# A change to a kernel

A Trainium2 kernel in raw Bass. Each change is traced through the code before it is run; then its result is given, and at the end why.

## The inputs

From the reference program:

~~~python
kernel_name = 'mk_gnn_resnorm_d1_gnn_r32_6c48cc'
~~~

The reference program's inputs, by name, type and shape:

~~~text
x: float32 [3125, 128]
src: int32 [100000]
dst: int32 [100000]
L0_gnn_Wq: float32 [2, 128, 128]
L0_gnn_bq: float32 [2, 128]
L0_gnn_Wk: float32 [2, 128, 128]
L0_gnn_bk: float32 [2, 128]
L0_gnn_Wv: float32 [2, 128, 128]
L0_gnn_bv: float32 [2, 128]
L0_gnn_Wo: float32 [2, 128, 128]
L0_gnn_bo: float32 [2, 128]
L0_gnn_Wpos: float32 [2, 128, 128]
L0_gnn_bpos: float32 [2, 128]
L0_gnn_Wdeg: float32 [2, 1, 128]
L0_gnn_bdeg: float32 [2, 128]
L0_gnn_ln1_g: float32 [2, 128]
L0_gnn_ln1_b: float32 [2, 128]
L0_gnn_ln2_g: float32 [2, 128]
L0_gnn_ln2_b: float32 [2, 128]
L0_gnn_W1: float32 [2, 128, 512]
L0_gnn_b1: float32 [2, 512]
L0_gnn_W2: float32 [2, 512, 128]
L0_gnn_b2: float32 [2, 128]
~~~

## The kernel

This version passes the check below. Parts that the changes do not touch are left out, as marked.

~~~python
import numpy as np
import concourse.bass as bass
from concourse import mybir
from contextlib import ExitStack
F32 = mybir.dt.float32
BF16 = mybir.dt.bfloat16
I32 = mybir.dt.int32
ALU = mybir.AluOpType
ACT = mybir.ActivationFunctionType
AX = mybir.AxisListType
N, E, D, H, L, FF = 3125, 100000, 128, 8, 2, 512
HD = D // H
P = 128
NT = -(-N // P)
NLAST = N - (NT - 1) * P
GC = 8
GE = GC * P
NG = -(-E // GE)
ELAST = E - (NG - 1) * GE
LAST_CHUNKS = -(-ELAST // P)
MW = D + H
SLOTS = 4
UN = 5
NU = NT // UN
FC = FF // P
LO = 64
HI = -(-N // LO)
HB = 28
NHB = NG * GC // HB
FOLD_AT = 3
CLOSING_ACT = 2
RESIDUAL_AT = {2: 3, 4: 2}
EPS = 1e-5
CLIP = 50.0
SCALE = float(HD) ** 0.5
MEAN_DEG = (E + N) / N
TOFF = 32
MAXPAIRS = NG * NT
WORD_BITS = 12
WORD = 1 << WORD_BITS
# ... lines 41 to 43 left out
def gnn_program(nc, x_d, src_d, dst_d, W, out_d):
    ctx = ExitStack()
    with ctx:
        def sb(name, shape, dt=F32):
            return ctx.enter_context(nc.sbuf_tensor(name, shape, dt))
        def sem(name):
            return ctx.enter_context(nc.semaphore(name))
        def spread(ap, axis, n):
            new = ap.unsqueeze(axis)
            shape = list(new.shape)
            shape[axis] = n
            return new.broadcast_to(shape)
        def sems(name, n=L):
            return [sem(f"{name}{i}") for i in range(n)]
        x = sb("x", [P, NT, D])
        qkv = sb("qkv", [P, NT, 3 * D])
        q_parts = sb("q_parts", [P, NT, 3 * D], BF16)
        acc = sb("acc", [P, NT, MW])
        x_first = qkv[:, :, 0:D]
        kv = sb("kv", [P, SLOTS, GC, 2 * D])
        dst_hi = sb("dst_hi", [NG, GE], BF16)
        dst_lo = sb("dst_lo", [NG, GE], BF16)
        dst_col = sb("dst_col", [P, GC, NG])
        src_idx = sb("src_idx", [P, GC, NG], I32)
        idx = sb("idx", [P, SLOTS, GC], I32)
        pair_tab = sb("pair_tab", [1, NG + 2], I32)
        dist = sb("dist", [P, GE], BF16)
        hotT = sb("hotT", [P, 2, GE], BF16)
        hot = sb("hot", [P, 2, GC, P])
        prod = sb("prod", [P, GE])
        dots = sb("dots", [P, GC * H])
        not_nan = sb("not_nan", [P, GC * H])
        clipped = sb("clipped", [P, GC * H])
        att = sb("att", [P, GC * H])
        msg = sb("msg", [P, 2, GC, MW])
        pick = sb("pick", [NG, 2, P], BF16)
        ident = sb("ident", [P, P])
        ones = sb("ones", [P, P])
        zeros = sb("zeros", [P, 512], BF16)
        below = sb("below", [NG, NG])
        node_row = sb("node_row", [P, NT * P])
        neg_node = sb("neg_node", [P, NT])
        is_node = sb("is_node", [P, NT])
        eps_col = sb("eps_col", [P, 1])
        wfold = sb("wfold", [P, L, 3 * D])
# ... lines 89 to 120 left out
        def row_buf(k, dt=F32):
            return kv_flat[0:NG, k * GE:(k + 1) * GE].bitcast(dt) if dt != F32 else kv_flat[0:NG, k * GE:(k + 1) * GE]
        src_i, dst_i, src_f, dst_f, tmp_f = row_buf(0, I32), row_buf(1, I32), row_buf(2), row_buf(3), row_buf(4)
        tmp_i = row_buf(5, I32)
        tmp_j = row_buf(6, I32)
# ... lines 126 to 133 left out
        EC = NG * GC
        def carve(at, a, b):
            return qf[:, at:at + a * b].rearrange("p (a b) -> p a b", b=b)
        hot_lo = [carve(i * LO * HB, LO, HB) for i in range(2)]
        hot_hi = [carve(2 * LO * HB + i * HI * HB, HI, HB) for i in range(2)]
        AT = 2 * (LO + HI) * HB
# ... lines 140 to 145 left out
        src_ci = qkv_flat[:, 2000:2000 + EC].bitcast(I32)
        lo_i = qkv_flat[:, 3000:3000 + EC].bitcast(I32)
        hi_i = qkv_flat[:, 4000:4000 + EC].bitcast(I32)
        self_dots, self_ok, self_clip, self_scores = (
            hot[:, 0, :, :].rearrange("p c n -> p (c n)")[:, k * NT * H:(k + 1) * NT * H] for k in range(4))
        hid = kv_flat[:, 0:UN * FF].rearrange("p (u f) -> p u f", u=UN)
        ps = ctx.enter_context(nc.psum_tensor("ps", [P, 8, 512], F32))
        qd = [ps[:, 2 * b:2 * b + 2, :].rearrange("p b n -> p (b n)") for b in range(2)]
        agg = ps[:, 4:6, 0:MW]
        dst_rows = ps[:, 6:8, :].rearrange("p b n -> p (b n)")
        tp = [ps[:, 5 + u % 3, 0:P] for u in range(UN)]
        wide = [ps[:, u, :] for u in range(UN)]
        cnt = ps[0:LO, 4, 0:HI]
        kv_tab = [nc.dram_tensor(f"kv_tab{l}", [NT * P, 2 * D], F32) for l in range(L)]
        rows_clear = sem("rows_clear")
        consts = sem("consts")
        edges_in = sem("edges_in")
        x_clear = sem("x_clear")
        x_in = sem("x_in")
        raw_in = sems("raw_in")
        kept_in = sems("kept_in")
        chain = sem("chain")
        src_rows = sem("src_rows")
        src_T = sem("src_T")
        dst_T = sem("dst_T")
        cols_read = sem("cols_read")
        hot_ready = sem("hot_ready")
        hot_used = sem("hot_used")
        dst_split = sem("dst_split")
        dst_parts = sem("dst_parts")
        ext_steps = sem("ext_steps")
        ext_ready = sem("ext_ready")
        npair_ready = sem("npair_ready")
        pair_ps = sem("pair_ps")
        tab_ready = sem("tab_ready")
        sq_ready = sem("sq_ready")
        sq_sum = sem("sq_sum")
        deg_sd = sem("deg_sd")
        f_pos = sem("f_pos")
# ... lines 185 to 206 left out
        q_rest = sem("q_rest")
        self_prod = sem("self_prod")
        self_dot = sem("self_dot")
        self_mask = sem("self_mask")
        self_att = sem("self_att")
        self_exp = sem("self_exp")
        self_msg = sem("self_msg")
        idx_ready = sems("idx_ready")
        kv_in = [sems(f"kv_in{l}_", SLOTS) for l in range(L)]
        row_ready = sems("row_ready")
        dist_done = sems("dist_done")
        hotT_ready = sems("hotT_ready")
        hotT_used = sems("hotT_used")
        prod_done = sems("prod_done")
        dot_done = sems("dot_done")
        mask_done = sems("mask_done")
        att_done = sems("att_done")
        exp_done = sems("exp_done")
        msg_done = sems("msg_done")
        gathering = sems("gathering")
        hot_done = sems("hot_done")
        agg_done = sems("agg_done")
        evac_done = sems("evac_done")
        rs_done = sem("rs_done")
        bo_added = sems("bo_added")
        b2_added = sems("b2_added")
        picked = sems("picked")
        ag_done = sems("ag_done")
        agT_ps = sems("agT_ps")
        agT_done = sems("agT_done")
        o_ps = sems("o_ps")
        x2_done = sems("x2_done")
        h_ps = sems("h_ps")
        h_done = sems("h_done")
        y_ps = sems("y_ps")
        y_b = sems("y_b")
# ... lines 243 to 249 left out
        NCONST = 11
        RAW_LOADS = 16
        KEPT_LOADS = 4
        def pair_words(eng, base):
            read = {}
            def word(d):
                if d not in read:
                    w = eng.value_load(pair_tab[0:1, bass.ds(base + d + 2, 1)], min_val=0, max_val=MAXPAIRS * WORD + WORD - 1)
                    least = 0 if isinstance(base, int) and base + d < 0 else 1
                    read[d] = (eng.snap((w >> WORD_BITS).with_bounds(min_val=least, max_val=MAXPAIRS)),
                               eng.snap((w & (WORD - 1)).with_bounds(min_val=1, max_val=MAXPAIRS + TOFF)))
                return read[d]
            return word
        def tile_of(eng, pr, shift):
            return eng.snap((pr + TOFF - shift).with_bounds(min_val=0, max_val=NT - 1))
        def after(eng, semaphore, n):
            if not isinstance(n, int) or n > 0:
                eng.wait_ge(semaphore, n)
        def pipelined(eng, *stages):
            def step(s, v):
                for lag, stage in stages:
                    if not isinstance(s, int) or 0 <= s - lag < NT:
                        stage(s - lag, (v - lag) % UN)
            peeled = 1 + -(-max(lag for lag, _ in stages) // UN)
            for s in range(peeled * UN):
                step(s, s % UN)
            with eng.Fori(peeled, NU) as i:
                for v in range(UN):
                    step(UN * i + v, v)
            for s in range(NT, NT + max(lag for lag, _ in stages)):
                step(s, s % UN)
        def straight(eng, *stages):
            for s in range(NT + max(lag for lag, _ in stages)):
                for lag, stage in stages:
                    if 0 <= s - lag < NT:
                        stage(s - lag, (s - lag) % UN)
        def at(t):
            return bass.ds(t, 1)
        @block.sync
        def _(sp):
            sp.wait_ge(rows_clear, 2)
            for rows, d in ((src_i, src_d), (dst_i, dst_d)):
                sp.dma_start(rows[0:NG - 1, :], d[0:(NG - 1) * GE].rearrange("(g e) -> g e", e=GE)).then_inc(edges_in, 16)
                sp.dma_start(rows[NG - 1:NG, 0:ELAST], d[(NG - 1) * GE:E].rearrange("(g e) -> g e", g=1)).then_inc(edges_in, 16)
            sp.dma_start(x[:, 0:NT - 1, :], x_d[0:(NT - 1) * P, :].rearrange("(t p) d -> p t d", p=P)).then_inc(x_in, 16)
            sp.wait_ge(x_clear, 1)
            sp.dma_start(x[0:NLAST, NT - 1, :], x_d[(NT - 1) * P:N, :]).then_inc(x_in, 16)
            for l in range(L):
                after(sp, f_done, l)
                def load(to, what, done=raw_in):
                    sp.dma_start(to, what).then_inc(done[l], 16)
                load(wpos, W["Wpos"][l])
                for n, k in enumerate(("Wq", "Wk", "Wv")):
                    load(wqkv[:, n * D:(n + 1) * D], W[k][l])
                for n, k in enumerate(("ln1_g", "ln1_b", "ln2_g", "ln2_b", "bpos", "bdeg")):
                    load(vecs[:, l, n:n + 1], W[k][l:l + 1, :].rearrange("a p -> p a"))
                load(vecs[:, l, 6:7], W["Wdeg"][l].rearrange("a p -> p a"))
                for n, k in enumerate(("bq", "bk", "bv")):
                    load(bqkv_row[:, n * D:(n + 1) * D], W[k][l:l + 1, :])
                load(w1, W["W1"][l])
                load(b1_row, W["b1"][l:l + 1, :])
            for l in range(L):
                load(wo[:, l, :], W["Wo"][l], kept_in)
                load(w2[:, l, :, :], W["W2"][l].rearrange("(c p) n -> p c n", p=P), kept_in)
                load(bo_bc[:, l, :], W["bo"][l, :].partition_broadcast(P), kept_in)
                load(b2_bc[:, l, :], W["b2"][l, :].partition_broadcast(P), kept_in)
            for l in range(L):
                table = kv_tab[l][:, :].rearrange("(t p) d -> p t d", p=P)
                with sp.Fori(0, NU) as i:
                    sp.wait_ge(qkv_done[l], UN * i + UN)
                    sp.dma_start(table[:, bass.ds(UN * i, UN), :], qkv[:, bass.ds(UN * i, UN), D:3 * D]).then_inc(tab_out[l], 16)
            sp.wait_ge(self_msg, L * NU)
            sp.wait_ge(q_rest, L * NU)
            sp.wait_ge(tab_out[L - 1], 16 * NU)
            sp.dma_start(x_first[:, 0:NT - 1, :], x_d[0:(NT - 1) * P, :].rearrange("(t p) d -> p t d", p=P)).then_inc(first_in, 16)
            sp.dma_start(x_first[0:NLAST, NT - 1, :], x_d[(NT - 1) * P:N, :]).then_inc(first_in, 16)
            with sp.Fori(0, NU - 1) as i:
                sp.wait_ge(fin_z, i + 1)
                sp.wait_ge(fin_z2, i + 1)
                sp.dma_start(out_d[bass.ds(UN * P * i, UN * P), :].rearrange("(t p) d -> p t d", p=P),
                             x[:, bass.ds(UN * i, UN), :]).then_inc(out_done, 16)
            sp.wait_ge(fin_z, NU)
            sp.wait_ge(fin_z2, NU)
            sp.dma_start(out_d[(NT - UN) * P:(NT - 1) * P, :].rearrange("(t p) d -> p t d", p=P),
                         x[:, NT - UN:NT - 1, :]).then_inc(out_done, 16)
            sp.dma_start(out_d[(NT - 1) * P:N, :], x[0:NLAST, NT - 1, :]).then_inc(out_done, 16)
            sp.wait_ge(out_done, 16 * (NU + 1))
        @block.gpsimd
        def _(pool):
            pool.memset(src_i, -1).then_inc(rows_clear, 1)
            pool.memset(dst_i, -1).then_inc(rows_clear, 1)
            pool.memset(x[:, NT - 1, :], 0.0).then_inc(x_clear, 1)
            pool.memset(ident[:, :], 0.0).then_inc(consts, 1)
            pool.wait_ge(consts, 1)
            pool.affine_select(out=ident[:, :], in_=ident[:, :], compare_op=ALU.not_equal, fill=1.0, base=0,
                               pattern=[[-1, P]], channel_multiplier=1).then_inc(consts, 1)
            pool.iota(lo_ref, pattern=[[1, LO], [0, HB]], base=0, channel_multiplier=0,
                      allow_small_or_imprecise_dtypes=True).then_inc(consts, 1)
            pool.iota(hi_ref, pattern=[[1, HI], [0, HB]], base=0, channel_multiplier=0,
                      allow_small_or_imprecise_dtypes=True).then_inc(consts, 1)
            pool.memset(ones[:, :], 1.0).then_inc(consts, 1)
            pool.memset(is_node[:, :], 1.0).then_inc(consts, 1)
            pool.memset(zeros[:, :], 0.0).then_inc(consts, 1)
            pool.wait_ge(consts, 7)
            pool.affine_select(out=is_node[:, :], in_=is_node[:, :], compare_op=ALU.is_ge, fill=0.0, base=N - 1,
                               pattern=[[-P, NT]], channel_multiplier=-1).then_inc(consts, 1)
            pool.affine_select(out=below[:, :], in_=ones[0:NG, 0:NG], compare_op=ALU.is_ge, fill=0.0, base=-1,
                               pattern=[[1, NG]], channel_multiplier=-1).then_inc(consts, 1)
            pool.iota(neg_node[:, :], pattern=[[-P, NT]], base=0, channel_multiplier=-1,
                      allow_small_or_imprecise_dtypes=True).then_inc(consts, 1)
            pool.iota(node_row[:, :], pattern=[[1, NT * P]], base=0, channel_multiplier=0,
                      allow_small_or_imprecise_dtypes=True).then_inc(consts, 1)
            pool.wait_ge(src_rows, 2)
            nc.gpsimd.tensor_scalar(tmp_f, dst_f, 0.0, float(2 * NT * P), ALU.is_lt, ALU.mult).then_inc(ext_steps, 1)
            pool.wait_ge(ext_steps, 1)
            nc.gpsimd.tensor_tensor(tmp_f, tmp_f, dst_f, ALU.add).then_inc(ext_steps, 1)
            for l in range(L):
                pool.wait_ge(raw_in[l], 16 * RAW_LOADS)
                nc.gpsimd.tensor_tensor(pos1, wpos, ident[:, :], ALU.add).then_inc(f_pos, 1)
            for l in range(L):
                pool.wait_ge(kept_in[l], 16 * KEPT_LOADS)
                with pool.Fori(0, NT) as t:
                    pool.wait_ge(z_done[2 * l], t + 1)
                    nc.gpsimd.tensor_tensor(x[:, at(t), :], x[:, at(t), :], bo_bc[:, l, :].unsqueeze(1), ALU.add).then_inc(bo_added[l], 1)
                pool.wait_ge(tab_out[l], 16 * NU)
                def gather(u, i, g, first=False, chunks=GC):
                    pool.wait_ge(idx_ready[l], g + 1)
                    if not first:
                        pool.wait_ge(msg_done[l], g - SLOTS + 1)
                    pool.sem_inc(gathering[l], 1)
                    for c in range(chunks):
                        pool.indirect_dma_start(kv[:, u, c, :], None, kv_tab[l][:, :],
                                                bass.IndirectOffsetOnAxis(ap=idx[:, u, c:c + 1], axis=0)).then_inc(kv_in[l][u], 16)
                for u in range(SLOTS):
                    gather(u, 0, u, first=True)
                with pool.Fori(1, NG // SLOTS) as i:
                    for u in range(SLOTS):
                        gather(u, i, SLOTS * i + u)
                for u in range(NG % SLOTS):
                    gather(u, NG // SLOTS, NG // SLOTS * SLOTS + u, chunks=LAST_CHUNKS if u == NG % SLOTS - 1 else GC)
                with pool.Fori(0, NT) as t:
                    pool.wait_ge(z_done[2 * l + 1], t + 1)
                    nc.gpsimd.tensor_tensor(x[:, at(t), :], x[:, at(t), :], b2_bc[:, l, :].unsqueeze(1), ALU.add).then_inc(b2_added[l], 1)
        @block.scalar
        def _(act):
            links = [0]
            def link(ins):
                links[0] += 1
                ins.then_inc(act_chain, 1)
                act.wait_ge(act_chain, links[0])
            def stats_sd(k):
                act.wait_ge(mv_done, 3 * k + 3)
                nc.scalar.activation(sd[:, :], var[:, :], ACT.Sqrt, bias=eps_col[:, :]).then_inc(sd_done, 1)
            def normalise(k):
                def stage(t, u):
                    after(act, tp_done[k], t - UN + 1)
                    nc.scalar.activation(z[:, u:u + 1, :], x[:, at(t), :], ACT.Identity,
                                         bias=nmr[:, at(t)], scale=rstd[:, at(t)]).then_inc(z_done[k], 1)
                return stage
            act.wait_ge(dst_split, 1)
            nc.scalar.activation(dst_hi[:, :], tmp_i, ACT.Copy, scale=float(P)).then_inc(dst_parts, 1)
            nc.scalar.activation(dst_lo[:, :], tmp_j, ACT.Copy).then_inc(dst_parts, 1)
            stats_sd(0)
            for l in range(L):
                act.wait_ge(f_posT_ps, l + 1)
                nc.scalar.activation(posT, ps[:, 5, 0:P], ACT.Copy).then_inc(f_posT, 1)
                link(nc.scalar.activation(cvec[:, 0:1], ps[:, 5, P:P + 1], ACT.Identity, bias=vecs[:, l, 4:5]))
                link(nc.scalar.activation(cvec[:, 1:2], cvec[:, 0:1], ACT.Identity, bias=vecs[:, l, 5:6]))
                nc.scalar.activation(c_bc, ones[:, :], ACT.Copy, scale=cvec[:, 1:2])
                nc.scalar.activation(wd_bc, ones[:, :], ACT.Copy, scale=vecs[:, l, 6:7]).then_inc(f_cols, 1)
                act.wait_ge(f_w_ps, l + 1)
                nc.scalar.activation(wfold[:, l, :], ps[:, 6, 0:3 * D], ACT.Copy, scale=vecs[:, l, 0:1]).then_inc(f_w, 1)
                nc.scalar.activation(w1g[:, l, :], w1, ACT.Copy, scale=vecs[:, l, 2:3])
                act.wait_ge(f_b_ps, l + 1)
                nc.scalar.activation(bfold[:, l, :], ps[:, 7, 0:3 * D], ACT.Copy)
                nc.scalar.activation(degw[:, l, :], ps[:, 5, 0:3 * D], ACT.Copy)
                nc.scalar.activation(b1f[:, l, :], ps[:, 6, 0:FC], ACT.Copy).then_inc(f_done, 1)
            act.wait_ge(nmr_done, 1)
            for t in range(UN):
                normalise(0)(t, t)
            act.wait_ge(sq_sum, 1)
            nc.scalar.activation(dcol[:, 1:2], ps[:, 7, 0:1], ACT.Sqrt, scale=1.0 / (N - 1)).then_inc(deg_sd, 1)
            for l in range(L):
                if l:
                    stats_sd(2 * l)
                act.wait_ge(nmr_done, 2 * l + 1)
                def copy_zT(t, u):
                    act.wait_ge(tp_done[2 * l], t + 1)
                    after(act, qkv_ps[l], t - UN + 1)
                    nc.scalar.activation(zT[:, u, :], tp[u], ACT.Copy).then_inc(zT_done[2 * l], 1)
                def normalise_next(t, u):
                    if not (l == 0 and isinstance(t, int) and t < UN):
                        normalise(2 * l)(t, u)
                pipelined(act, (0, normalise_next), (1, copy_zT))
                def pick_rows(g):
                    nc.scalar.activation(pick[:, bass.ds(g % 2, 1), :], spread(ident[0:NG, at(g)], 2, P), ACT.Copy).then_inc(picked[l], 1)
                pick_rows(0)
                pick_rows(1)
                with act.Fori(0, NU) as i:
                    tb = bass.ds(UN * i, UN)
                    act.wait_ge(qkv_done[l], UN * i + UN)
                    nc.scalar.activation(q_parts[:, tb, 0:D], qkv[:, tb, 0:D], ACT.Copy).then_inc(q_part[0], 1)
                with act.Fori(0, NU) as i:
                    tb = bass.ds(UN * i, UN)
                    act.wait_ge(q_rest, l * NU + i + 1)
                    nc.scalar.activation(q_parts[:, tb, D:2 * D], acc[:, tb, 0:D], ACT.Copy).then_inc(q_part[1], 1)
                act.sem_inc(hotT_used[l], 2)
                act.sem_inc(hotT_ready[l], 1)
                if l == 0:
                    act.wait_ge(tab_ready, 1)
                def one_hots(word, d, g):
                    a = word(d - 1)[0]
                    b, shift = word(d)
                    act.wait_ge(row_ready[l], g + 1)
                    pick_rows(g + 2)
                    with act.Fori(a, b) as pr:
                        t = tile_of(act, pr, shift)
                        act.wait_ge(hotT_ready[l], pr + 1)
                        nc.scalar.activation(dist[:, :], dst_rows, ACT.Abs, bias=neg_node[:, at(t)]).then_inc(dist_done[l], 1)
                        act.wait_ge(dist_done[l], pr + 1)
                        act.wait_ge(hotT_used[l], pr + 1)
                        nc.scalar.activation(hotT[:, bass.ds(pr % 2, 1), :], dist[:, :], ACT.Relu, bias=1.0, scale=-1.0).then_inc(hotT_ready[l], 1)
                def weights(u, g):
                    act.wait_ge(att_done[l], g + 1)
                    nc.scalar.activation(msg[:, u % 2, :, D:MW], att[:, :].rearrange("p (c h) -> p c h", h=H), ACT.Exp,
                                         scale=1.0 / SCALE).then_inc(exp_done[l], 1)
                word = pair_words(act, 0)
                one_hots(word, 0, 0)
                act.wait_ge(self_att, l + 1)
                nc.scalar.activation(acc[:, :, D:MW], self_scores.rearrange("p (t h) -> p t h", h=H), ACT.Exp,
                                     scale=1.0 / SCALE).then_inc(self_exp, 1)
                one_hots(word, 1, 1)
                with act.Fori(0, NG // SLOTS) as i:
                    word = pair_words(act, SLOTS * i)
                    for u in range(SLOTS):
                        weights(u, SLOTS * i + u)
                        one_hots(word, u + 2, SLOTS * i + u + 2)
                weights(0, NG - 2)
                weights(1, NG - 1)
                def copy_agT(t, u):
                    act.wait_ge(agT_ps[l], t + 1)
                    after(act, o_ps[l], t - UN + 1)
                    nc.scalar.activation(zT[:, u, :], tp[u], ACT.Copy).then_inc(agT_done[l], 1)
                pipelined(act, (0, copy_agT))
                stats_sd(2 * l + 1)
                act.wait_ge(nmr_done, 2 * l + 1 + 1)
                def gelu(t, u):
                    act.wait_ge(h_ps[l], t + 1)
                    after(act, y_ps[l], t - UN + 1)
                    for c in range(FC):
                        last = nc.scalar.activation(hid[:, u, c * P:(c + 1) * P], wide[u][:, c * P:(c + 1) * P], ACT.Gelu,
                                                    bias=b1f[:, l, c:c + 1])
                    last.then_inc(h_done[l], 1)
                pipelined(act, (0, normalise(2 * l + 1)), (2, gelu))
            stats_sd(2 * L)
            act.wait_ge(nmr_done, 2 * L + 1)
            with act.Fori(0, NU) as i:
                for u in range(CLOSING_ACT):
                    t = at(UN * i + u)
                    last = nc.scalar.activation(x[:, t, :], x[:, t, :], ACT.Identity, bias=nmr[:, t], scale=rstd[:, t])
                last.then_inc(fin_z, 1)
        @block.vector
        def _(dve):
            links = [0]
            def link(ins):
                links[0] += 1
                ins.then_inc(chain, 1)
                dve.wait_ge(chain, links[0])
            def tile_stats(k, t):
                nc.vector.bn_stats(stats[:, at(t), :], x[:, at(t), :]).then_inc(st_done[k], 1)
            def variance(k):
                dve.wait_ge(st_done[k], NT)
                nc.vector.tensor_tensor(half_gap[:, :], stats[:, :, 1], stats[:, :, 4], ALU.subtract)
                nc.vector.tensor_tensor(mean2[:, :], stats[:, :, 1], stats[:, :, 4], ALU.add)
                nc.vector.tensor_tensor(sq_dev[:, :], stats[:, :, 2], stats[:, :, 5], ALU.add).then_inc(mv_done, 1)
                dve.wait_ge(mv_done, 3 * k + 1)
                nc.vector.scalar_tensor_tensor(out=gap2[:, :], in0=half_gap[:, :], scalar=0.25, in1=half_gap[:, :],
                                               op0=ALU.mult, op1=ALU.mult).then_inc(mv_done, 1)
                dve.wait_ge(mv_done, 3 * k + 2)
                nc.vector.scalar_tensor_tensor(out=var[:, :], in0=sq_dev[:, :], scalar=1.0 / D, in1=gap2[:, :],
                                               op0=ALU.mult, op1=ALU.add).then_inc(mv_done, 1)
            def scales(k):
                dve.wait_ge(sd_done, k + 1)
                nc.vector.reciprocal(rstd[:, :], sd[:, :]).then_inc(rstd_done, 1)
                dve.wait_ge(rstd_done, k + 1)
                nc.vector.scalar_tensor_tensor(out=nmr[:, :], in0=mean2[:, :], scalar=-0.5, in1=rstd[:, :],
                                               op0=ALU.mult, op1=ALU.mult).then_inc(nmr_done, 1)
            dve.sem_inc(self_dot, 1)
            link(nc.vector.memset(eps_col[:, :], EPS))
            link(nc.vector.memset(dev[:, :], 0.0))
            dve.wait_ge(edges_in, 64)
            nc.vector.tensor_copy(src_f, src_i).then_inc(src_rows, 1)
            nc.vector.tensor_copy(dst_f, dst_i).then_inc(src_rows, 1)
            nc.vector.tensor_single_scalar(tmp_i, dst_i, 7, ALU.arith_shift_right)
            nc.vector.tensor_single_scalar(tmp_j, dst_i, P - 1, ALU.bitwise_and).then_inc(dst_split, 1)
            dve.wait_ge(x_in, 32)
            for t in range(NT):
                tile_stats(0, t)
            variance(0)
            def cols(bank):
                return ps[:, bank:bank + 2, 0:4 * NG]
            dve.wait_ge(src_T, 1)
            link(nc.vector.tensor_copy(src_ci.rearrange("p (b n) -> p b n", b=2), cols(0)))
            link(nc.vector.tensor_single_scalar(lo_i, src_ci, LO - 1, ALU.bitwise_and))
# ... lines 554 to 557 left out
            dve.wait_ge(ext_steps, 2)
            nc.vector.tensor_reduce(ext[:, 0:1], tmp_f, AX.X, ALU.min).then_inc(ext_ready, 1)
            dve.wait_ge(ext_ready, 1)
            link(nc.vector.tensor_copy(ext_i[:, :], ext[:, :]))
# ... lines 562 to 566 left out
            nc.vector.tensor_copy(dst_col[:, :, :].rearrange("p (b c) g -> p b (c g)", b=2), cols(2)).then_inc(cols_read, 1)
            nc.vector.tensor_scalar(src_idx[:, :, :].rearrange("p (b c) g -> p b (c g)", b=2), cols(0), 0.0, None, ALU.max).then_inc(cols_read, 1)
            dve.wait_ge(pair_ps, 1)
            first_ps, count_ps, tile_ps = (ps[0:1, 7, 128 * k:128 * k + NG] for k in (1, 2, 3))
# ... lines 571 to 580 left out
            with dve.Fori(0, NHB // 2) as i:
                for b in range(2):
                    k = 2 * i + b
                    dve.wait_ge(hot_used, k + 1)
                    nc.vector.tensor_tensor(hot_lo[b], lo_ref, spread(src_lo[:, bass.ds(k * HB, HB)], 1, LO), ALU.is_equal)
                    nc.vector.tensor_tensor(hot_hi[b], hi_ref, spread(src_hi[:, bass.ds(k * HB, HB)], 1, HI), ALU.is_equal).then_inc(hot_ready, 1)
            dve.wait_ge(hot_used, NHB + 2)
            dve.wait_ge(consts, NCONST)
# ... lines 589 to 599 left out
            for l in range(L):
# ... lines 601 to 603 left out
                def fetch_idx(u, g):
                    nc.vector.tensor_copy(idx[:, u, :], src_idx[:, :, bass.ds(g, 1)].rearrange("p c o -> p (c o)")).then_inc(idx_ready[l], 1)
                if l == 0:
                    dve.wait_ge(cols_read, 2)
# ... lines 608 to 611 left out
                def add_products(t, u):
                    dve.wait_ge(qkv_ps[l], t + 1)
                    nc.vector.tensor_tensor(qkv[:, at(t), :], qkv[:, at(t), :], wide[u][:, 0:3 * D].unsqueeze(1), ALU.add).then_inc(qkv_done[l], 1)
                def degree_and_bias(t):
                    nc.vector.scalar_tensor_tensor(out=qkv[:, at(t), :], in0=degw[:, l + 1, :].unsqueeze(1), scalar=degn[:, at(t)],
                                                   in1=bfold[:, l + 1, :].unsqueeze(1), op0=ALU.mult, op1=ALU.add).then_inc(qkv_ahead, 1)
                def add_degree(t, u):
                    dve.wait_ge(qkv_ps[l], t + 1)
                    nc.vector.scalar_tensor_tensor(out=qkv[:, at(t), :], in0=degw[:, l, :].unsqueeze(1), scalar=degn[:, at(t)],
                                                   in1=wide[u][:, 0:3 * D].unsqueeze(1), op0=ALU.mult, op1=ALU.add).then_inc(qkv_deg, 1)
                def add_bias(t, u):
                    dve.wait_ge(qkv_deg, t + 1)
                    nc.vector.tensor_tensor(qkv[:, at(t), :], qkv[:, at(t), :], bfold[:, l, :].unsqueeze(1), ALU.add).then_inc(qkv_done[l], 1)
# ... lines 625 to 629 left out
                def blocks():
                    return dve.Fori(0, NU)
                def rest(tb):
                    return acc[:, tb, 0:D]
# ... lines 634 to 662 left out
                def evacuate(end, shift):
                    t = tile_of(dve, end - 1, shift)
                    dve.wait_ge(agg_done[l], end)
                    dve.wait_ge(evac_done[l], end + 1)
                    nc.vector.tensor_tensor(acc[:, at(t), :], acc[:, at(t), :],
                                            agg[:, bass.ds((end + 1) % 2, 1), :], ALU.add).then_inc(evac_done[l], 1)
                def one_hot(u, g, t):
                    nc.vector.tensor_tensor(hot[:, u % 2, :, :], spread(node_row[:, bass.ds(t * P, P)], 1, GC),
                                            dst_col[:, :, at(g)].broadcast_to([P, GC, P]), ALU.is_equal).then_inc(hot_done[l], 1)
                def further_tiles(u, g, a, b, shift):
                    with dve.If(b > a + 1):
                        with dve.Fori(a + 1, b) as pr:
                            dve.wait_ge(agg_done[l], pr)
                            one_hot(u, g, tile_of(dve, pr, shift))
                            evacuate(pr, shift)
# ... lines 678 to 729 left out
                def quotient(t, u):
                    if u == 0:
                        tb = bass.ds(t, UN)
                        nc.vector.tensor_tensor(ag[:, tb, :].rearrange("p t (h d) -> p t h d", d=HD),
                                                acc[:, tb, 0:D].rearrange("p t (h d) -> p t h d", d=HD),
                                                spread(rsum[:, tb, :], 3, HD), ALU.mult).then_inc(ag_done[l], UN)
                def residual(t, u):
                    if u in RESIDUAL_AT:
                        n = RESIDUAL_AT[u]
                        tb = bass.ds(t - n + 1, n)
                        dve.wait_ge(o_ps[l], t + 1)
                        nc.vector.tensor_tensor(x[:, tb, :], x[:, tb, :], ps[:, u - n + 1:u + 1, 0:D], ALU.add).then_inc(x2_done[l], n)
                        dve.wait_ge(x2_done[l], t + 1)
                        for k in range(n):
                            tile_stats(2 * l + 1, t - n + 1 + k)
# ... lines 745 to 747 left out
                def copy_zT(t, u):
                    dve.wait_ge(tp_done[2 * l + 1], t + 1)
                    after(dve, h_ps[l], t - UN + 1)
                    nc.vector.tensor_copy(zT[:, u, :], tp[u]).then_inc(zT_done[2 * l + 1], 1)
                def residual_2(t, u):
                    dve.wait_ge(b2_added[l], t + 1)
                    dve.wait_ge(y_ps[l], t + 1)
                    nc.vector.tensor_tensor(x[:, at(t), :], x[:, at(t), :], wide[u][:, 0:D].unsqueeze(1), ALU.add).then_inc(x3_done[l], 1)
                def residual_first(t, u):
                    dve.wait_ge(x3_done[l], t + 1)
                    nc.vector.tensor_tensor(x[:, at(t), :], x[:, at(t), :], x_first[:, at(t), :], ALU.add).then_inc(fin_add, 1)
                def stats_3(t, u):
                    if l == L - 1:
                        dve.wait_ge(fin_add, t + 1)
                    else:
                        dve.wait_ge(x3_done[l], t + 1)
                    tile_stats(2 * l + 2, t)
# ... lines 765 to 778 left out
        def _(pe):
            MM = nc.tensor.matmul
# ... lines 781 to 783 left out
            for which, bank, done in ((src_f, 0, src_T), (dst_f, 2, dst_T)):
                for c in range(GC):
                    last = nc.tensor.transpose(ps[:, bank + c // 4, (c % 4) * NG:(c % 4 + 1) * NG], which[:, c * P:(c + 1) * P], ident[0:NG, 0:NG])
                last.then_inc(done, 1)
            def count(i):
                for b in range(2):
                    pe.wait_ge(hot_ready, 2 * i + b + 1)
                    for c in range(HB):
                        last = MM(cnt, hot_lo[b][:, :, c], hot_hi[b][:, :, c], start=False, stop=True, skip_group_check=True)
                    last.then_inc(hot_used, 1)
            pe.wait_ge(consts, NCONST)
            pe.wait_ge(npair_ready, 1)
            MM(ps[0:1, 7, 128:128 + NG], npair[:, :], below[:, :], start=True, stop=True)
            MM(ps[0:1, 7, 256:256 + NG], npair[:, :], ident[0:NG, 0:NG], start=True, stop=True)
            MM(ps[0:1, 7, 384:384 + NG], tiles[:, 0:1], ident[0:NG, 0:NG], start=True, stop=True).then_inc(pair_ps, 1)
            def fold_transpose(l):
                pe.wait_ge(f_pos, l + 1)
                after(pe, f_done, l)
                nc.tensor.transpose(ps[:, 5, 0:P], pos1, ident[:, :])
                MM(ps[:, 5, P:P + 1], pos1, vecs[:, l, 1:2], start=True, stop=True).then_inc(f_posT_ps, 1)
            def fold_weights(l):
                pe.wait_ge(f_posT, l + 1)
                MM(ps[:, 6, 0:3 * D], posT, wqkv, start=True, stop=True).then_inc(f_w_ps, 1)
            def fold_biases(l):
                pe.wait_ge(f_cols, l + 1)
                pe.wait_ge(tab_ready, 1)
                MM(ps[:, 7, 0:3 * D], c_bc, wqkv, start=True, stop=False)
                MM(ps[:, 7, 0:3 * D], ones[0:1, :], bqkv_row, start=False, stop=True)
                MM(ps[:, 5, 0:3 * D], wd_bc, wqkv, start=True, stop=True)
                pe.wait_ge(f_w, l + 1)
                for c in range(FC):
                    MM(ps[:, 6, c:c + 1], w1[:, c * P:(c + 1) * P], vecs[:, l, 3:4], start=True, stop=False)
                    last = MM(ps[:, 6, c:c + 1], b1_row[:, c * P:(c + 1) * P], ones[0:1, 0:1], start=False, stop=True)
                last.then_inc(f_b_ps, 1)
            pe.wait_ge(consts, 7)
            MM(cnt, zeros[:, 0:LO], zeros[:, 0:HI], start=True, stop=False, skip_group_check=True)
# ... lines 820 to 829 left out
            pe.wait_ge(f_done, L)
            MM(ps[:, 7, 0:1], ones[:, :], dcol[:, 0:1], start=True, stop=True).then_inc(sq_sum, 1)
            for l in range(L):
                def transposed(k):
                    def stage(t, u):
                        pe.wait_ge(z_done[k], t + 1)
                        after(pe, zT_done[k], t - 1)
                        nc.tensor.transpose(tp[u], z[:, u, :], ident[:, :]).then_inc(tp_done[k], 1)
                    return stage
                def project_qkv(t, u):
                    pe.wait_ge(zT_done[2 * l], t + 1)
                    after(pe, qkv_done[l] if l else qkv_deg, t - UN + 1)
                    MM(wide[u][:, 0:3 * D], zT[:, u, :], wfold[:, l, :], start=True, stop=True).then_inc(qkv_ps[l], 1)
                if l == 0:
                    pe.wait_ge(cols_read, 2)
                    pe.wait_ge(deg_sd, 1)
                pipelined(pe, (0, transposed(2 * l)), (1, project_qkv))
                if l == 0:
                    pe.wait_ge(dst_parts, 2)
                pe.wait_ge(qkv_done[l], NT)
                def broadcast_rows(gp, g, a):
                    pe.wait_ge(picked[l], g + 1)
                    if a is not None:
                        pe.wait_ge(dist_done[l], a)
                    for half in range(2):
                        cut = slice(512 * half, 512 * half + 512)
                        for part, start in ((dst_hi, True), (dst_lo, False)):
                            last = MM(dst_rows[:, cut], pick[:, gp, :], part[:, cut], start=start, stop=not start)
                    last.then_inc(row_ready[l], 1)
                def gather_q(u, g, a, b, shift):
                    if not (isinstance(g, int) and g < 2):
                        pe.wait_ge(prod_done[l], g - 1)
                    def gather_pair(pr, first):
                        t = tile_of(pe, pr, shift)
                        pe.wait_ge(hotT_ready[l], pr + 2)
                        for c in range(GC):
                            for k in range(3):
                                last = MM(qd[u % 2][:, c * P:(c + 1) * P], hotT[:, bass.ds(pr % 2, 1), c * P:(c + 1) * P],
                                          q_parts[:, at(t), k * D:(k + 1) * D], start=first and c % 4 == 0 and k == 0,
                                          stop=True, skip_group_check=True)
                        last.then_inc(hotT_used[l], 1)
                    gather_pair(a, True)
                    with pe.If(b > a + 1):
                        with pe.Fori(a + 1, b) as pr:
                            gather_pair(pr, False)
                def sum_pair(u, pr):
                    pe.wait_ge(hot_done[l], pr + 1)
                    pe.wait_ge(evac_done[l], pr + 1)
                    for c in range(GC):
                        last = MM(agg[:, bass.ds(pr % 2, 1), :], hot[:, u % 2, c, :], msg[:, u % 2, c, :], start=(c == 0), stop=(c == GC - 1))
                    last.then_inc(agg_done[l], 1)
                def sum_further(u, a, b):
                    with pe.If(b > a + 1):
                        with pe.Fori(a + 1, b) as pr:
                            sum_pair(u, pr)
                def pe_group(u, g, word, d, more=True, ahead=True):
                    if more:
                        gather_q(u + 1, g + 1, word(d)[0], *word(d + 1))
                    if ahead:
                        broadcast_rows(u % 2, g + 2, word(d + 1)[0])
                    if not (isinstance(g, int) and g == 0):
                        sum_further(u + 1, word(d - 2)[0], word(d - 1)[0])
                    pe.wait_ge(msg_done[l], g + 1)
                    sum_pair(u, word(d - 1)[0])
                word = pair_words(pe, 0)
                broadcast_rows(0, 0, None)
                pe.wait_ge(q_part[2], l * NU + NU)
                gather_q(0, 0, word(-1)[0], *word(0))
                broadcast_rows(1, 1, word(0)[0])
                for g in range(SLOTS):
                    pe_group(g, g, word, g)
                with pe.Fori(1, NG // SLOTS) as i:
                    word = pair_words(pe, SLOTS * i)
                    for u in range(SLOTS):
                        pe_group(u, SLOTS * i + u, word, u)
                word = pair_words(pe, 0)
                pe_group(0, NG - 2, word, NG - 2, ahead=False)
                pe_group(1, NG - 1, word, NG - 1, more=False, ahead=False)
                sum_further(1, word(NG - 2)[0], word(NG - 1)[0])
                def transpose_ag(t, u):
                    pe.wait_ge(ag_done[l], t + 1)
                    after(pe, agT_done[l], t - 1)
                    nc.tensor.transpose(tp[u], ag[:, t, :], ident[:, :]).then_inc(agT_ps[l], 1)
                def project_out(t, u):
                    pe.wait_ge(agT_done[l], t + 1)
                    after(pe, x2_done[l], t - UN + 1)
                    MM(wide[u][:, 0:D], zT[:, u, :], wo[:, l, :], start=True, stop=True).then_inc(o_ps[l], 1)
                straight(pe, (0, transpose_ag), (1, project_out))
                def hidden(t, u):
                    pe.wait_ge(zT_done[2 * l + 1], t + 1)
                    after(pe, x3_done[l], t - UN + 1)
                    for c in range(FC):
                        last = MM(wide[u][:, c * P:(c + 1) * P], w1g[:, l, c * P:(c + 1) * P], zT[:, u, :], start=True, stop=True)
                    last.then_inc(h_ps[l], 1)
                def project_ffn(t, u):
                    pe.wait_ge(h_done[l], t + 1)
                    for c in range(FC):
                        last = MM(wide[u][:, 0:D], hid[:, u, c * P:(c + 1) * P], w2[:, l, c, :], start=(c == 0), stop=(c == FC - 1))
                    last.then_inc(y_ps[l], 1)
                pipelined(pe, (0, transposed(2 * l + 1)), (1, hidden), (3, project_ffn))
_WEIGHTS = ["Wq", "bq", "Wk", "bk", "Wv", "bv", "Wo", "bo", "Wpos", "bpos", "Wdeg", "bdeg",
            "ln1_g", "ln1_b", "ln2_g", "ln2_b", "W1", "b1", "W2", "b2"]
def kernel(**inputs):
# ... lines 933 to 938 left out
    def given(name):
        a = _np.ascontiguousarray(inputs[name])
        arrays[f"in_{name}"] = a
        return nc.dram_tensor(f"in_{name}", a.shape, _mybir.dt.from_np(a.dtype), kind="ExternalInput").ap()
    x, src, dst = given("x"), given("src"), given("dst")
    weights = {k: given(f"L0_gnn_{k}") for k in _WEIGHTS}
    out = nc.dram_tensor("out_0", (N, D), _mybir.dt.float32, kind="ExternalOutput").ap()
# ... lines 946 to 949 left out
~~~

## The check

Each version is built for the chip and then run in the instruction-level simulator with its race detector on. The run must end, and the outputs must be finite and agree with the reference within bounds. A version can fail by a data race, a semaphore race, a deadlock, NaN or inf, wrong values, a read of memory that it has not written, or a refusal by the build. The simulator fills memory that was never written with NaN and refuses most reads of bytes that still belong to an earlier tile.

## Change 1, to the kernel above

~~~diff
--- before.py
+++ after.py
@@ -20,6 +20,8 @@
 LAST_CHUNKS = -(-ELAST // P)
 MW = D + H
 SLOTS = 4
+ROWS = 3
+TURN = 2 * ROWS
 UN = 5
 NU = NT // UN
 FC = FF // P
@@ -61,8 +63,7 @@
         acc = sb("acc", [P, NT, MW])
         x_first = qkv[:, :, 0:D]
         kv = sb("kv", [P, SLOTS, GC, 2 * D])
-        dst_hi = sb("dst_hi", [NG, GE], BF16)
-        dst_lo = sb("dst_lo", [NG, GE], BF16)
+        dst_rows = sb("dst_rows", [P, ROWS, GE], I32)
         dst_col = sb("dst_col", [P, GC, NG])
         src_idx = sb("src_idx", [P, GC, NG], I32)
         idx = sb("idx", [P, SLOTS, GC], I32)
@@ -76,7 +77,6 @@
         clipped = sb("clipped", [P, GC * H])
         att = sb("att", [P, GC * H])
         msg = sb("msg", [P, 2, GC, MW])
-        pick = sb("pick", [NG, 2, P], BF16)
         ident = sb("ident", [P, P])
         ones = sb("ones", [P, P])
         zeros = sb("zeros", [P, 512], BF16)
@@ -152,7 +152,6 @@
         ps = ctx.enter_context(nc.psum_tensor("ps", [P, 8, 512], F32))
         qd = [ps[:, 2 * b:2 * b + 2, :].rearrange("p b n -> p (b n)") for b in range(2)]
         agg = ps[:, 4:6, 0:MW]
-        dst_rows = ps[:, 6:8, :].rearrange("p b n -> p (b n)")
         tp = [ps[:, 5 + u % 3, 0:P] for u in range(UN)]
         wide = [ps[:, u, :] for u in range(UN)]
         cnt = ps[0:LO, 4, 0:HI]
@@ -171,8 +170,7 @@
         cols_read = sem("cols_read")
         hot_ready = sem("hot_ready")
         hot_used = sem("hot_used")
-        dst_split = sem("dst_split")
-        dst_parts = sem("dst_parts")
+        rows_in = [sems(f"rows_in{l}_", ROWS) for l in range(L)]
         ext_steps = sem("ext_steps")
         ext_ready = sem("ext_ready")
         npair_ready = sem("npair_ready")
@@ -213,7 +211,6 @@
         self_msg = sem("self_msg")
         idx_ready = sems("idx_ready")
         kv_in = [sems(f"kv_in{l}_", SLOTS) for l in range(L)]
-        row_ready = sems("row_ready")
         dist_done = sems("dist_done")
         hotT_ready = sems("hotT_ready")
         hotT_used = sems("hotT_used")
@@ -230,7 +227,6 @@
         rs_done = sem("rs_done")
         bo_added = sems("bo_added")
         b2_added = sems("b2_added")
-        picked = sems("picked")
         ag_done = sems("ag_done")
         agT_ps = sems("agT_ps")
         agT_done = sems("agT_done")
@@ -313,11 +309,20 @@
                 load(w2[:, l, :, :], W["W2"][l].rearrange("(c p) n -> p c n", p=P), kept_in)
                 load(bo_bc[:, l, :], W["bo"][l, :].partition_broadcast(P), kept_in)
                 load(b2_bc[:, l, :], W["b2"][l, :].partition_broadcast(P), kept_in)
+            sp.wait_ge(rows_clear, 3)
             for l in range(L):
                 table = kv_tab[l][:, :].rearrange("(t p) d -> p t d", p=P)
                 with sp.Fori(0, NU) as i:
                     sp.wait_ge(qkv_done[l], UN * i + UN)
                     sp.dma_start(table[:, bass.ds(UN * i, UN), :], qkv[:, bass.ds(UN * i, UN), D:3 * D]).then_inc(tab_out[l], 16)
+                for g in range(NG):
+                    r = g % ROWS
+                    if g >= ROWS:
+                        sp.wait_ge(exp_done[l], g - ROWS)
+                    elif l:
+                        sp.wait_ge(exp_done[l - 1], NG)
+                    n = min(GE, E - g * GE)
+                    sp.dma_start(dst_rows[:, r, 0:n], dst_d[g * GE:g * GE + n].partition_broadcast(P)).then_inc(rows_in[l][r], 16)
             sp.wait_ge(self_msg, L * NU)
             sp.wait_ge(q_rest, L * NU)
             sp.wait_ge(tab_out[L - 1], 16 * NU)
@@ -338,6 +343,7 @@
         def _(pool):
             pool.memset(src_i, -1).then_inc(rows_clear, 1)
             pool.memset(dst_i, -1).then_inc(rows_clear, 1)
+            pool.memset(dst_rows[:, :, :], -1).then_inc(rows_clear, 1)
             pool.memset(x[:, NT - 1, :], 0.0).then_inc(x_clear, 1)
             pool.memset(ident[:, :], 0.0).then_inc(consts, 1)
             pool.wait_ge(consts, 1)
@@ -406,9 +412,6 @@
                     nc.scalar.activation(z[:, u:u + 1, :], x[:, at(t), :], ACT.Identity,
                                          bias=nmr[:, at(t)], scale=rstd[:, at(t)]).then_inc(z_done[k], 1)
                 return stage
-            act.wait_ge(dst_split, 1)
-            nc.scalar.activation(dst_hi[:, :], tmp_i, ACT.Copy, scale=float(P)).then_inc(dst_parts, 1)
-            nc.scalar.activation(dst_lo[:, :], tmp_j, ACT.Copy).then_inc(dst_parts, 1)
             stats_sd(0)
             for l in range(L):
                 act.wait_ge(f_posT_ps, l + 1)
@@ -441,10 +444,6 @@
                     if not (l == 0 and isinstance(t, int) and t < UN):
                         normalise(2 * l)(t, u)
                 pipelined(act, (0, normalise_next), (1, copy_zT))
-                def pick_rows(g):
-                    nc.scalar.activation(pick[:, bass.ds(g % 2, 1), :], spread(ident[0:NG, at(g)], 2, P), ACT.Copy).then_inc(picked[l], 1)
-                pick_rows(0)
-                pick_rows(1)
                 with act.Fori(0, NU) as i:
                     tb = bass.ds(UN * i, UN)
                     act.wait_ge(qkv_done[l], UN * i + UN)
@@ -457,15 +456,14 @@
                 act.sem_inc(hotT_ready[l], 1)
                 if l == 0:
                     act.wait_ge(tab_ready, 1)
-                def one_hots(word, d, g):
+                def one_hots(word, d, r, n):
                     a = word(d - 1)[0]
                     b, shift = word(d)
-                    act.wait_ge(row_ready[l], g + 1)
-                    pick_rows(g + 2)
+                    act.wait_ge(rows_in[l][r], 16 * (n + 1))
                     with act.Fori(a, b) as pr:
                         t = tile_of(act, pr, shift)
                         act.wait_ge(hotT_ready[l], pr + 1)
-                        nc.scalar.activation(dist[:, :], dst_rows, ACT.Abs, bias=neg_node[:, at(t)]).then_inc(dist_done[l], 1)
+                        nc.scalar.activation(dist[:, :], dst_rows[:, r, :], ACT.Abs, bias=neg_node[:, at(t)]).then_inc(dist_done[l], 1)
                         act.wait_ge(dist_done[l], pr + 1)
                         act.wait_ge(hotT_used[l], pr + 1)
                         nc.scalar.activation(hotT[:, bass.ds(pr % 2, 1), :], dist[:, :], ACT.Relu, bias=1.0, scale=-1.0).then_inc(hotT_ready[l], 1)
@@ -474,18 +472,22 @@
                     nc.scalar.activation(msg[:, u % 2, :, D:MW], att[:, :].rearrange("p (c h) -> p c h", h=H), ACT.Exp,
                                          scale=1.0 / SCALE).then_inc(exp_done[l], 1)
                 word = pair_words(act, 0)
-                one_hots(word, 0, 0)
+                one_hots(word, 0, 0, 0)
                 act.wait_ge(self_att, l + 1)
                 nc.scalar.activation(acc[:, :, D:MW], self_scores.rearrange("p (t h) -> p t h", h=H), ACT.Exp,
                                      scale=1.0 / SCALE).then_inc(self_exp, 1)
-                one_hots(word, 1, 1)
-                with act.Fori(0, NG // SLOTS) as i:
-                    word = pair_words(act, SLOTS * i)
-                    for u in range(SLOTS):
-                        weights(u, SLOTS * i + u)
-                        one_hots(word, u + 2, SLOTS * i + u + 2)
-                weights(0, NG - 2)
-                weights(1, NG - 1)
+                one_hots(word, 1, 1, 0)
+                with act.Fori(0, NG // TURN) as i:
+                    word = pair_words(act, TURN * i)
+                    for u in range(TURN):
+                        g = TURN * i + u
+                        weights(u, g)
+                        one_hots(word, u + 2, (u + 2) % ROWS, TURN // ROWS * i + (u + 2) // ROWS)
+                word = pair_words(act, 0)
+                for g in range(NG // TURN * TURN, NG):
+                    weights(g, g)
+                    if g + 2 < NG:
+                        one_hots(word, g + 2, (g + 2) % ROWS, (g + 2) // ROWS)
                 def copy_agT(t, u):
                     act.wait_ge(agT_ps[l], t + 1)
                     after(act, o_ps[l], t - UN + 1)
@@ -540,8 +542,6 @@
             dve.wait_ge(edges_in, 64)
             nc.vector.tensor_copy(src_f, src_i).then_inc(src_rows, 1)
             nc.vector.tensor_copy(dst_f, dst_i).then_inc(src_rows, 1)
-            nc.vector.tensor_single_scalar(tmp_i, dst_i, 7, ALU.arith_shift_right)
-            nc.vector.tensor_single_scalar(tmp_j, dst_i, P - 1, ALU.bitwise_and).then_inc(dst_split, 1)
             dve.wait_ge(x_in, 32)
             for t in range(NT):
                 tile_stats(0, t)
@@ -844,18 +844,7 @@
                     pe.wait_ge(cols_read, 2)
                     pe.wait_ge(deg_sd, 1)
                 pipelined(pe, (0, transposed(2 * l)), (1, project_qkv))
-                if l == 0:
-                    pe.wait_ge(dst_parts, 2)
                 pe.wait_ge(qkv_done[l], NT)
-                def broadcast_rows(gp, g, a):
-                    pe.wait_ge(picked[l], g + 1)
-                    if a is not None:
-                        pe.wait_ge(dist_done[l], a)
-                    for half in range(2):
-                        cut = slice(512 * half, 512 * half + 512)
-                        for part, start in ((dst_hi, True), (dst_lo, False)):
-                            last = MM(dst_rows[:, cut], pick[:, gp, :], part[:, cut], start=start, stop=not start)
-                    last.then_inc(row_ready[l], 1)
                 def gather_q(u, g, a, b, shift):
                     if not (isinstance(g, int) and g < 2):
                         pe.wait_ge(prod_done[l], g - 1)
@@ -882,20 +871,16 @@
                     with pe.If(b > a + 1):
                         with pe.Fori(a + 1, b) as pr:
                             sum_pair(u, pr)
-                def pe_group(u, g, word, d, more=True, ahead=True):
+                def pe_group(u, g, word, d, more=True):
                     if more:
                         gather_q(u + 1, g + 1, word(d)[0], *word(d + 1))
-                    if ahead:
-                        broadcast_rows(u % 2, g + 2, word(d + 1)[0])
                     if not (isinstance(g, int) and g == 0):
                         sum_further(u + 1, word(d - 2)[0], word(d - 1)[0])
                     pe.wait_ge(msg_done[l], g + 1)
                     sum_pair(u, word(d - 1)[0])
                 word = pair_words(pe, 0)
-                broadcast_rows(0, 0, None)
                 pe.wait_ge(q_part[2], l * NU + NU)
                 gather_q(0, 0, word(-1)[0], *word(0))
-                broadcast_rows(1, 1, word(0)[0])
                 for g in range(SLOTS):
                     pe_group(g, g, word, g)
                 with pe.Fori(1, NG // SLOTS) as i:
@@ -903,8 +888,8 @@
                     for u in range(SLOTS):
                         pe_group(u, SLOTS * i + u, word, u)
                 word = pair_words(pe, 0)
-                pe_group(0, NG - 2, word, NG - 2, ahead=False)
-                pe_group(1, NG - 1, word, NG - 1, more=False, ahead=False)
+                pe_group(0, NG - 2, word, NG - 2)
+                pe_group(1, NG - 1, word, NG - 1, more=False)
                 sum_further(1, word(NG - 2)[0], word(NG - 1)[0])
                 def transpose_ag(t, u):
                     pe.wait_ge(ag_done[l], t + 1)
~~~

### Trace

1. The hunks in order.
 - Constants: `ROWS = 3`, `TURN = 6`.
 - SBUF: `dst_hi`, `dst_lo` and `pick` go; `dst_rows` [128, 3, 1024] int32 arrives.
 - PSUM: the `dst_rows` view of banks 6 and 7 goes.
 - Semaphores: `dst_split`, `dst_parts`, `row_ready` (2) and `picked` (2) go; `rows_in` (2 x 3) arrives.
 - SP: a wait `rows_clear` >= 3, then per layer 98 broadcast loads of `dst_d`, paced by `exp_done`.
 - Pool: a third `rows_clear` memset, on `dst_rows`.
 - ACT: the hi/lo casts and `pick_rows` go; `one_hots` takes `r, n`; the group loop is unrolled by 6 with a static tail.
 - DVE: two integer ops into `tmp_i` and `tmp_j` go.
 - PE: `broadcast_rows`, its waits and the `dst_parts` wait go; `pe_group` loses `ahead`.

2. Space and semaphores. `dst_rows` takes 3*1024*4 = 12288 bytes per partition. The removed buffers took 2048 + 2048 + 512 = 4608. Growth is 7680 bytes. The full total cannot be formed, because lines 89 to 120 are left out. Semaphores: six removed, six added, so the count is level.

3. Constants: NG = ceil(100000/1024) = 98, ELAST = 100000 - 99328 = 672, and NT = 25. For g = 97, `n = min(1024, 672)` = 672 and the source slice ends at exactly E. Nothing is read beyond the tensor.

4. Does the memset race with the loads or weaken the older wait? Pool does `src_i`, `dst_i` and then `dst_rows`, all on one FIFO queue. `sp.wait_ge(rows_clear, 2)` is therefore met by the first two. `sp.wait_ge(rows_clear, 3)` stands before any load into `dst_rows`, and that line orders memset against load.

5. Is the new load legal? It is an int32 copy with no cast, issued from SP, whose source repeats over partitions. The Trainium skill's page on DMA bandwidth and descriptors permits a repeated source and asks only that each destination element be named once. `dst_rows[:, r, 0:n]` names each once. Descriptors are one run per partition, far below the limit. The dtype matches, since the same `d` already loads into the int32 rows.

6. ACT loop arithmetic. NG // TURN = 16, so the loop covers g = 0..95.
 - i = 0, u = 0: weights(0), then `one_hots(word, 2, 2, 0)`, group 2 in slot 2, first use.
 - i = 0, u = 1: group 3, slot 0, n = 1, waiting for 32. 
 - i = 7, u = 3: group 47, slot 5 % 3 = 2, n = 14 + 1 = 15. 47 // 3 = 15 agrees.
 - i = 15, u = 5: group 97, slot 7 % 3 = 1, n = 30 + 2 = 32. 97 // 3 = 32 agrees.
 The tail runs weights(96) and weights(97) with parities 0 and 1, and `g + 2 < NG` is false for both. The pair word index peaks at 90 + 7 + 2 = 99 in a table of 100. The unrolling is right.

7. Slot reuse on SP. The line is `sp.wait_ge(exp_done[l], g - ROWS)` for g >= 3. The load of group g overwrites what `one_hots` of group g-3 reads. ACT's order is one_hots(0), self exp, one_hots(1), weights(0), one_hots(2), weights(1), one_hots(3), and so on. So one_hots(k) stands just before weights(k-1), whose completion makes `exp_done` = k. With k = g-3 the wait for g-3 is exactly enough when k >= 1.
 - g = 4: waits for 1, i.e. weights(0), which follows one_hots(1) on ACT's strict FIFO. Ordered.
 - g = 50: waits for 47, i.e. weights(46), which follows one_hots(47). Ordered.
 - g = 97: waits for 94, i.e. weights(93), after one_hots(94). Ordered.
 - g = 3: waits for `exp_done[l] >= 0`. That is true at reset. No weights(-1) exists.

8. Can anything else order the load of group 3 behind group 0? Between them SP issues only the loads of groups 1 and 2. In layer 0 these carry no wait at all. In layer 1 they wait for `exp_done[0]` >= 98, which says nothing about layer 1's slot 0. SP never waits on `rows_in`, `dist_done` or `hotT_ready`. The DVE edge code is left out, but only SP issues these loads, and SP's printed stream has no other wait; a priming increment of `exp_done` would only weaken the waits.

9. What happens to slot 0. Load 0 writes `dst_rows[:, 0, 0:1024]` and load 3 writes the same bytes with both in flight. The skill's DMA page states that two DMAs through the same engine or queue are not ordered in their writes; only the completion semaphore orders them. That is write against write with nothing between. Then `nc.scalar.activation(dist[:, :], dst_rows[:, r, :], ACT.Abs, ...)` for group 0 reads slot 0 after `rows_in[l][0]` >= 16, while load 3 may be writing or may have landed. This is a read against an unordered write.

10. The same pair harms the semaphore. Both loads add 16 to `rows_in[l][0]`, so the wait for 16 can be met by a mixture of increments. If load 3 lands before ACT reads, which is likely since ACT first waits for `q_rest`, group 0 also gets group 3's destinations, hence wrong q rows.

11. Remaining places. In the last group, slot 1 columns 672..1023 keep group 94's destinations instead of -1. Those edges gather a finite q or zero, and the dot passes through a clip. `hot` is built from `dst_col`, which still carries -1 padding, so their one-hot rows are zero and nothing is summed. That suspicion does not hold.

12. Removed PE waits guarded banks 6 and 7, now unused in the edge phase. `gather_q` retains `prod_done`, `hotT_ready` and `q_part`. The read of int32 by ACT converts to fp32, and bf16 rounding of large distances cannot reach zero or one, so the one-hot is sound.

13. Deadlock? SP blocks on `exp_done[0]` >= 94 at most before layer 1's table stores. ACT reaches that with loads up to group 96 issued: weights(93) needs one_hots up to group 94, loaded after `exp_done` >= 91. No cycle.

14. Weighing. The first fault met is the load of group 3 over slot 0, whose wait value is zero. It is present on every schedule and in both layers. The overlapping writes come before ACT's ambiguous wait and before any wrong output, so a data race is the forecast, with a semaphore race next and wrong values behind it.

Verdict before the run: it fails with a data race (chance of passing: 4 in 100).

### Result

The version failed with a data race.

~~~text
RaceCondition: Single-core race (core 0)
WRITE(dst_rows) without proper synchronization with prior op WRITE(dst_rows) that updates rows_in0_0 to 16, but this WRITE only waited on rows_in0_0 >= 0. Both are SDMA packets (numbered per (queue, engine) ring, over the whole run, in the order their producers registered them): prior is packets on HWDGE queue of SP (qSPDynamicHW) engines 0,1,2,3,4,5,6,7,8,9,10,11,12,13,14,15 (#51 on engine 0); current is packets on HWDGE queue of SP (qSPDynamicHW) engines 0,1,2,3,4,5,6,7,8,9,10,11,12,13,14,15 (#54 on engine 0): same ring (engine 0), but no packet from #51 up to (not including) #54 carries DMB [cut]
Prior Instruction I-127 :  SP DMACopy out=[dt.int32@dst_rows_set:[[3072, 128], [1, 1024]]] in=[dt.int32@in_dst_set:[[0, 128], [1, 1024]]] queue=qSPDynamicHW mode=Copy oob_is_err=True cce_op=AluOpType.bypass single_packet=False ant_dge_precooked=True  update:S[rows_in0_0]+=16
Current Instruction I-131 :  SP DMACopy wait:S[exp_done0]>=0 out=[dt.int32@dst_rows_set:[[3072, 128], [1, 1024]]] in=[dt.int32@in_dst_set+3072:[[0, 128], [1, 1024]]] queue=qSPDynamicHW mode=Copy oob_is_err=True cce_op=AluOpType.bypass single_packet=False ant_dge_precooked=True  update:S[rows_in0_0]+=16
~~~

## Trying a fix

Steps 7 to 9 found this: I-131, reading `in_dst_set+3072`, is group 3; its printed wait `exp_done0>=0` is `g - ROWS`. Prior I-127 is group 0, whose `rows_in0_0` nobody awaited for SP. The message is cut after "carries DMB". Group 3 needs a nonzero count.

~~~diff
--- before.py
+++ after.py
@@ -319,5 +319,5 @@
                     r = g % ROWS
                     if g >= ROWS:
-                        sp.wait_ge(exp_done[l], g - ROWS)
+                        sp.wait_ge(exp_done[l], max(g - ROWS, 1))
                     elif l:
                         sp.wait_ge(exp_done[l - 1], NG)
~~~

Group 3 now waits for `weights(0)`, which follows `one_hots(0)` and its wait on `rows_in[l][0]` on ACT; that orders both the overwrite and the next increments, in each layer. Groups 4 to 97 keep their counts. No deadlock is expected: `weights(0)` needs destination rows of groups 0 and 1 only, both issued earlier. Space and semaphore count stay the same. The remaining risk is a fault in left-out DVE lines or one hidden by the first stop. Chance of passing: 88 in 100.

The patched version passed the check.

The pass confirms `max(g - ROWS, 1)` and, in the simulator, the rest of the change with it; the patched version was not run on a chip. The fault is cured. The new wait is stricter than the slot needs: in each layer load 3 now waits for `weights(0)`, although `self_exp`, which ACT raises right after `one_hots(word, 0, 0, 0)`, would already have been enough. The first loads of the three slots in layer 1 wait for `exp_done[0]` to reach `NG` and need no mending.

## Why change 1 failed

The deciding rule stands in the Trainium skill's DMA page: a completion semaphore orders two DMAs' writes, and a shared ring does not. Within a layer, before the change, PE rewrote `dst_rows` for each group after the first only after `pe.wait_ge(dist_done[l], a)`, so ACT's reads of the earlier group were over. On a chip, group 0 could read group 3's destinations or a mixture, and one count of 16 could be filled from both loads.

The trace in hindsight. Steps 7 to 9 decided it, and the message names that very pair. Step 12, a side step, is false where it says that the removed PE waits guarded banks 6 and 7. Only the `dist_done` wait did; `picked` and `dst_parts` guarded the SBUF operands `pick`, `dst_hi` and `dst_lo`, which are gone too. Nor is the `q_part` wait inside `gather_q`; it stands before the first call and is kept. The forecast does not rest on this. Recounted: 12288 - 4608 = 7680 bytes; six semaphores out, six in; group 47 in slot 2 with n = 15; group 97 in slot 1 with n = 32; word index 99 in a table of 100.

Step 8 touched the left-out DVE edge code but rested on SP's printed stream. Step 10's mixed count on `rows_in` is a real second harm of the same wait; the patched version lacks it, since load 3 is issued only after ACT's wait for load 0 was met. Its pass also bears out steps 11 and 13 on stale tail columns and deadlock, in the simulator.

To carry over. When a ring of DMA-loaded slots is paced by a consumer count such as `g - ROWS`, evaluate the wait at the first reuse of each slot: a value of 0 orders nothing, and sharing a queue with the earlier load does not order the writes.
